# A change to a kernel

A Trainium2 kernel in raw Bass. Each change is traced through the code before it is run; then its result is given, and at the end why.

## The inputs

From the reference program:

~~~python
kernel_name = 'mk_vit_tower_cls_d2_tok_img768_r4_66144b'
~~~

The reference program's inputs, by name, type and shape:

~~~text
x: float32 [32, 3, 64, 64]
cls_tok: float32 [1, 1, 192]
L0_tok_W: float32 [192, 768]
L0_tok_b: float32 [192]
L0_attn_w_qkv: float32 [192, 576]
L0_attn_b_qkv: float32 [576]
L0_attn_w_l: float32 [12, 12]
L0_attn_b_l: float32 [12]
L0_attn_w_w: float32 [12, 12]
L0_attn_b_w: float32 [12]
L0_attn_w_proj: float32 [192, 192]
L0_attn_b_proj: float32 [192]
L0_ffn_norm_scale: float32 [192]
L0_ffn_gate_w: float32 [16, 192]
L0_ffn_gate_b: float32 [16]
L0_ffn_mlp1_w: float32 [16, 768, 192]
L0_ffn_mlp1_b: float32 [16, 768]
L0_ffn_mlp2_w: float32 [16, 192, 384]
L0_ffn_mlp2_b: float32 [16, 192]
L1_attn_Wb: float32 [192, 192]
L1_attn_bb: float32 [192]
L1_attn_Wd: float32 [192, 1]
L1_attn_bd: float32 [1]
L1_attn_Wi: float32 [192, 192]
L1_attn_bi: float32 [192]
L1_attn_gamma: float32 [192]
L1_attn_beta: float32 [192]
L1_ffn_router_w: float32 [192, 8]
L1_ffn_wi: float32 [8, 192, 768]
L1_ffn_wo: float32 [8, 768, 192]
~~~

## The kernel

This version passes the check below. Parts that the changes do not touch are left out, as marked.

~~~python
import math
from contextlib import ExitStack
import concourse.bass as bass
from concourse import mybir
F32 = mybir.dt.float32
F32R = mybir.dt.float32r
BF16 = mybir.dt.bfloat16
I32 = mybir.dt.int32
ALU = mybir.AluOpType
ACT = mybir.ActivationFunctionType
AX_X = mybir.AxisListType.X
IMAGES, PATCHES, DIM = 32, 16, 192
SEQ = PATCHES + 1
TOKENS = IMAGES * SEQ
IMG_TILE = 7
TILE = IMG_TILE * SEQ
NTILES = -(-IMAGES // IMG_TILE)
# ... lines 18 to 23 stand in the diff
HEADS, HDIM = 12, 16
HG = HEADS // 2
HROWS = HG * SEQ
HD = HG * HDIM
E0, F0, TOPK = 16, 384, 4
# ... lines 29 to 32 left out
C0, C1 = F0 // 128, F1 // 128
W1C = 768
W2C0, W2C1 = C0 * DIM, C1 * DIM
NBLK = DIM // 3
LIMIT = 7.0
EPS = 1e-5
PI = 3.14159265358979
TWO_PI_HI = 6.28125
TWO_PI_LO = 2 * PI - TWO_PI_HI
MAGIC = 12582912.0
def layout(blocks):
    at, out = 0, {}
# ... lines 45 to 55 left out
RW, RW_COLS = layout([
    ("ones", 128), ("bv", DIM), ("bw", HEADS * SEQ), ("b2", DIM)])
def build(nc, xp, tokw, rows, pk1, pk2, w0, w1, out):
    ctx = ExitStack()
    with ctx:
        def sb(name, shape, dt=F32, stack=ctx):
            return stack.enter_context(nc.sbuf_tensor(name, shape, dt))
# ... lines 63 to 69 stand in the diff
        xw = sb("xw", [128, NTILES, DIM])
        xt = sb("xt", [128, 2, TOKENS])
        stats = sb("stats", [128, NTILES, 6])
        mv = sb("mv", [128, NTILES, 2])
# ... lines 74 to 79 stand in the diff
        gmax = sb("gmax", [128, NTILES])
        gsum = sb("gsum", [128, NTILES])
        grec = sb("grec", [128, NTILES])
        gexp = sb("gexp", [128, NTILES, E0])
# ... lines 84 to 86 left out
        same = [sb(f"same{k}", [128, NTILES, E0]) for k in range(2)]
# ... lines 88 to 92 left out
        eps_col, half_pi_col = eps_t[:, 0:1], hpi_t[:, 0:1]
        comb_t = sb("comb_t", [16, TOKENS])
# ... lines 95 to 113 left out
        raw1 = [sb(f"raw1_{k}", [128, 2 * W1C]) for k in range(2)]
        raw2 = [sb(f"raw2_{k}", [128, W2C1]) for k in range(2)]
        w1_hi = [sb(f"w1_hi{k}", [128, 2 * W1C], F32R) for k in range(2)]
        w1_lo = [sb(f"w1_lo{k}", [128, 2 * W1C], F32R) for k in range(2)]
# ... lines 118 to 135 left out
        abd = [sb(f"abd{k}", [128, HEADS, TILE], stack=early) for k in range(3)]
        qd = sb("qd", [128, 2, IMAGES, HROWS], stack=early)
        early.close()
# ... lines 139 to 162 stand in the diff
        hid_lo = [sb(f"hid_lo{k}", [128, C0, TOKENS], F32R, stack=late) for k in range(2)]
        w2_hi = [sb(f"w2_hi{k}", [128, 2 * W2C1], F32R, stack=late) for k in range(2)]
        lin = sb("lin", [128, C0, TOKENS], stack=late)
        gact = sb("gact", [128, C0, TOKENS], stack=late)
        comb_bc = sb("comb_bc", [128, E0, TOKENS], stack=late)
        late.close()
        last = ExitStack()
# ... lines 170 to 172 left out
        xsrt = sb("xsrt", [128, 3, TOKENS + HALF], F32R, stack=last)
# ... lines 174 to 177 left out
        acc = gact
        rows_dram = nc.dram_tensor("rows_dram", (TOKENS, ROW), F32).ap()
        comb_dram = nc.dram_tensor("comb_dram", (E0, TOKENS), F32).ap()
        ps = ctx.enter_context(nc.psum_tensor("ps", [128, 8, 512], F32))
# ... lines 182 to 184 left out
        def p2(name, r=128):
            a, n = PK2[name]
            return pk2_sb[0:r, a:a + n]
# ... lines 188 to 191 left out
        def rw(name, r=1):
            a, n = RW[name]
            return rows_sb[0:r, a:a + n]
        def tile_cols(i):
            return slice(TILE * i, TILE * i + ROWS[i])
        tokw_in, rows_in, pk1_in, pk2_in, ident_in = (sem(n) for n in ("tokw_in", "rows_in", "pk1_in", "pk2_in", "ident_in"))
        xp_in = [sem(f"xp_in{i}") for i in range(NTILES)]
        cleared = sem("cleared")
        tok_mm, dve_step = sem("tok_mm"), sem("dve_step")
        ln = [dict(mean=sem(f"ln{k}_mean"), sd=sem(f"ln{k}_sd"), xn=sem(f"ln{k}_xn")) for k in range(5)]
        tr = [dict(mm=sem(f"tr{k}_mm"), act=sem(f"tr{k}_act"), dve=sem(f"tr{k}_dve")) for k in range(5)]
        qk_mm, q_ready, k_ready, v_mm, v_ready = (sem(n) for n in ("qk_mm", "q_ready", "k_ready", "v_mm", "v_ready"))
        qd_ready, sc_mm, sco_ready, mixes_ready, lg_mm, lg_ready = (sem(n) for n in (
            "qd_ready", "sc_mm", "sco_ready", "mixes_ready", "lg_mm", "lg_ready"))
        lg_shift, exp_ready, prob_ready = (sem(n) for n in ("lg_shift", "exp_ready", "prob_ready"))
        mix_mm, abd_ready, abd_act, proj_mm = (
            sem(n) for n in ("mix_mm", "abd_ready", "abd_act", "proj_mm"))
        rms_sd, rms_rs, scaled_ready, t_ready = (sem(n) for n in ("rms_sd", "rms_rs", "scaled_ready", "t_ready"))
        wq_split, p2_split, v_out, qkv_in, bv_in = (sem(n) for n in ("wq_split", "p2_split", "v_out", "qkv_in", "bv_in"))
        rt = [dict(mm=sem(f"rt{k}_mm"), shift=sem(f"rt{k}_shift"), exp=sem(f"rt{k}_exp")) for k in range(2)]
# ... lines 212 to 218 stand in the diff
               for k, names in enumerate((
                   ("w1_hi", "w1_lo", "w2_hi", "w2_lo", "up", "gact", "lin", "scaled", "clamp", "aval", "hid_hi", "hid_lo", "down"),
                   ("w1_hi", "w1_lo", "w2_hi", "w2_lo", "up", "hid_hi", "hid_lo", "down", "y_act", "y_dve")))]
        wall_mm, bvec_ready, dec_ready, inj_ready = (sem(n) for n in ("wall_mm", "bvec_ready", "dec_ready", "inj_ready"))
# ... lines 223 to 235 stand in the diff
        UP_BANKS = (0, 1, 2, 6)
        Y_BANKS = ((4, 5), (3, 7))
        FINAL_BANKS = (0, 1, 2, 6, 3)
# ... lines 239 to 245 stand in the diff
        ATTEND_BANKS = (0, 1, 2, 3, 4)
        PROJ_BANKS = (5, 6, 7, 0, 1)
        TURN_BANKS = {0: (0, 1, 2, 3, 4), 2: (2, 3, 4, 5, 6), 3: (1, 2, 3, 4, 5), 4: (5, 6, 7, 0, 1)}
        QKV_AT = slice(PK1["wqkv_a"][0], PK1["wqkv_b"][0] + 3 * DIM)
        QKV_TAIL = slice(PK1["wqkv_b"][0], QKV_AT.stop)
# ... lines 251 to 267 left out
        def _(sp):
            sp.dma_start(tokw_sb[:], tokw.rearrange("p (c d) -> p c d", d=DIM)).then_inc(tokw_in, 16)
            for i in range(NTILES):
                cols = slice(PIXC * TILE * i, PIXC * (TILE * i + ROWS[i]))
                sp.dma_start(xp_sb[:, cols], xp[:, cols]).then_inc(xp_in[i], 16)
            sp.dma_start(pk1_sb[:, QKV_AT.start:QKV_TAIL.start], pk1[:, QKV_AT.start:QKV_TAIL.start]).then_inc(qkv_in, 16)
            for half in (slice(0, KB), slice(KB, 128)):
# ... lines 275 to 281 stand in the diff
            for half in (slice(0, KB), slice(KB, 128)):
                sp.dma_start(pk2_sb[half, SPLIT2_TAIL], pk2[0:KB, SPLIT2_TAIL]).then_inc(pk2_in, 16)
            def load1(layer, dram, e, k):
                sp.dma_start(raw1[k][:], dram[bass.ds(e, 1), :, 0:2 * W1C].rearrange("a p c -> (a p) c"))\
                  .then_inc(layer["s"]["raw1"][k], 16)
# ... lines 287 to 323 left out
        def _(act):
            act.dma_start(ident[:], pk1[:, 0:128]).then_inc(ident_in, 16)
            def root(k, i):
                r = ROWS[i]
                act.wait_ge(ln[k]["mean"], i + 1)
                if k == 0 and i == 0:
                    act.wait_ge(cleared, CLEARED)
                act.activation(sd[0:r, i:i + 1], mv[0:r, i, 1:2], ACT.Sqrt, bias=eps_t[0:r, :]).then_inc(ln[k]["sd"], 1)
            def high_turned(k, i):
                act.wait_ge(tr[k]["mm"], i + 1)
                act.activation(xs[:, :, tile_cols(i)], ps[:, TURN_BANKS[k][i], 0:256].rearrange("p (c t) -> p c t", c=2)
                               [:, :, 0:ROWS[i]], ACT.Copy).then_inc(tr[k]["act"], 1)
# ... lines 336 to 441 left out
            def period0(p, k, pair, age, has_up, has_next):
# ... lines 443 to 484 left out
                if has_up:
# ... lines 486 to 489 left out
                    if age == 0:
                        gated(2)
                        split_w2_whole()
                        high(0, p, age > 0)
                    else:
                        high(0, p, age > 0)
                        gated(2)
# ... lines 497 to 504 stand in the diff
                    high_turned(3, i - 2)
            high_turned(3, 3)
            high_turned(3, 4)
            def wall_out(func, dst, n, half):
                bank, a = 2 * (n // 2) + half, 64 * (n % 2)
                act.wait_ge(wall_mm, bank // 2 + 1)
                return act.activation(dst, ps[a:a + 64, bank, 0:HALF], func, bias=p2("ball")[a:a + 64, n:n + 1])
# ... lines 512 to 553 stand in the diff
                act.activation(xcat[0:r, i, 0:DIM], xn[0:r, i, :], ACT.Copy).then_inc(cat_hi, 1)
            exps(1, E1)
            act.wait_ge(count_mm, 1)
            act.activation(counts[:], ps[0:E1 * NTILES, COUNT_BANK, 0:128], ACT.Copy).then_inc(count_out, 1)
            def sorted_out(half, c):
                act.wait_ge(sort_mm, half + 1)
# ... lines 560 to 583 left out
            def y_out(b):
                s = moe[1]
                to = 0 if b == 0 else act.value_load(offs[0:1, b:b + 1], min_val=0, max_val=TOKENS)
# ... lines 587 to 610 left out
        def _(pool):
            pool.memset(eps_t[:], EPS).then_inc(cleared, 1)
            pool.memset(eps2_t[:], EPS * EPS).then_inc(cleared, 1)
            pool.memset(hpi_t[:], PI / 2).then_inc(cleared, 1)
# ... lines 615 to 620 stand in the diff
            pool.iota(at_row[:], [[1, TOKENS]], base=0, channel_multiplier=0, allow_small_or_imprecise_dtypes=True)\
                .then_inc(pool_step, 1)
# ... lines 623 to 655 left out
            pool.dma_start(comb_dram[:, :], comb_t[:]).then_inc(comb_out, 16)
            pool.wait_ge(comb_out, 16)
            for n, (a, b) in enumerate(((1, 2), (2, 4), (4, E0))):
                pool.dma_start(comb_bc[:, a:b, :], comb_dram[a:b, :].rearrange("e t -> (e t)").partition_broadcast(128)
                               .rearrange("p (e t) -> p e t", t=TOKENS)).then_inc(comb_in[n], 16)
# ... lines 661 to 674 stand in the diff
                                        h[0:r, i, :], None).then_inc(rows_out, 16)
            pool.wait_ge(rows_out, 16 * NTILES)
            n = len(SORTED) - 1
            pool.dma_start(hsrt[:, 0:n, :], rows_dram[0:128 * n, :].rearrange("(c p) d -> p c d", p=128)).then_inc(hs_in, 16)
            pool.dma_start(hsrt[0:SORTED[n], n, :], rows_dram[128 * n:TOKENS, :]).then_inc(hs_in, 16)
# ... lines 680 to 685 left out
        def _(dve):
            own = [0]
            def mark(ins):
                own[0] += 1
                ins.then_inc(dve_step, 1)
            def then(ins):
                mark(ins)
                dve.wait_ge(dve_step, own[0])
            def row_stats(k, src, i):
                s, r = ln[k], ROWS[i]
                then(dve.bn_stats(stats[0:r, i, :], src[0:r, i, 0:DIM]))
                dve.bn_aggr(mv[0:r, i, :], stats[0:r, i, :]).then_inc(s["mean"], 1)
# ... lines 698 to 704 left out
            def low_turned(k, i):
                r, bank, cols = ROWS[i], TURN_BANKS[k][i], tile_cols(i)
                dve.wait_ge(tr[k]["act"], i + 1)
                dve.tensor_tensor(xa_lo[:, cols], ps[:, bank, 0:r], xs[:, 0, cols].bitcast(F32), ALU.subtract)\
                   .then_inc(tr[k]["dve"], 1)
                dve.tensor_tensor(xs[64:128, 1, cols], ps[64:128, bank, 128:128 + r], xs[64:128, 1, cols].bitcast(F32),
                                  ALU.subtract).then_inc(tr[k]["dve"], 1)
            def layer_norm(k, t, src, opened):
                for i in range(NTILES):
                    opened(i)
                    row_stats(k, src, i)
                    if i >= 1:
                        normalized(k, src, i - 1)
                    if i >= 3:
                        low_turned(t, i - 3)
                normalized(k, src, NTILES - 1)
                for i in range(2, NTILES):
                    low_turned(t, i)
# ... lines 723 to 842 left out
                dve.scalar_tensor_tensor(xw[0:r, i, :], h[0:r, i, 0:DIM], mv[0:r, i, 0:1], p2("scale", r), ALU.subtract, ALU.mult)\
# ... lines 844 to 881 left out
            def period0(p, k, pair, age, has_up, has_next):
# ... lines 883 to 906 left out
                def low_w1_half(n):
                    a, to = n * W1C, moe[0 if has_next else 1]
                    dve.wait_ge(s["up"], 6 * p)
                    dve.wait_ge(to["w1_hi"], (2 * p + 2 if has_next else 2 * (1 - k)) + n + 1)
                    dve.tensor_tensor(w1_lo[1 - k][:, a:a + W1C], raw1[1 - k][:, a:a + W1C],
                                      w1_hi[1 - k][:, a:a + W1C].bitcast(F32), ALU.subtract).then_inc(to["w1_lo"], 1)
# ... lines 913 to 948 left out
                if has_up:
                    scaled(0, p)
                    low_w1_half(0)
# ... lines 952 to 960 stand in the diff
                    clamp(1, p)
                    value(1, p)
                    low(0, p, True)
            logits()
# ... lines 965 to 1059 stand in the diff
                    dve.tensor_tensor(xcat[0:r, i, to], xn[0:r, i, of], xcat[0:r, i, of].bitcast(F32), ALU.subtract)\
                       .then_inc(cat_lo, 1)
            each = [128, NTILES, E1]
            g, x, v = gl[:, :, 0:E1], gexp[:, :, 0:E1], same[0][:, :, 0:E1]
            dve.wait_ge(rt[1]["mm"], NTILES)
            bank = ps[:, 6, 0:NTILES * E1].rearrange("p (t e) -> p t e", e=E1)
# ... lines 1066 to 1134 left out
            def low_w1_half(b, n):
                s, k, a = moe[1], b % 2, n * W1C
                dve.wait_ge(s["up"], C1 * b - C1)
                dve.wait_ge(s["w1_hi"], 2 * b + n + 1)
                dve.tensor_tensor(w1_lo[k][:, a:a + W1C], raw1[k][:, a:a + W1C], w1_hi[k][:, a:a + W1C].bitcast(F32),
                                  ALU.subtract).then_inc(s["w1_lo"], 1)
# ... lines 1141 to 1169 left out
        def _(pe):
# ... lines 1171 to 1176 left out
            def norm_turned(k, t, i):
                pe.wait_ge(ln[k]["xn"], i + 1)
                turned(t, xn, i)
# ... lines 1180 to 1312 left out
            def up0(p, k, j, age):
                s = moe[0]
                if age or j > 1:
                    pe.wait_ge(s["lin" if j % 2 else "gact"], C0 * p + j // 2)
# ... lines 1317 to 1335 stand in the diff
                  .then_inc(s["down"], 1)
            def combine_rows():
                pe.wait_ge(comb_ready, 1)
                for i, r in enumerate(ROWS):
                    b, c = (0, 128 * i) if i < 4 else (1, 0)
                    pe.transpose(ps[0:E0, b, c:c + r], comb[0:r, i, :], ident[0:r, 0:r]).then_inc(ct_mm, 1)
            def broadcast_first():
                pe.wait_ge(ct_ready, 2)
                for hh in range(2):
# ... lines 1345 to 1350 stand in the diff
                    pe.wait_ge(s["w1_hi"], 2 * p + 2)
                    pe.wait_ge(s["w1_lo"], 2 * p + 2)
                for j in range(6):
                    if has_up:
# ... lines 1355 to 1398 stand in the diff
            slots = E1 * NTILES
            flat = hot[0:TILE].rearrange("p e t -> p (e t)")
            pe.wait_ge(hot_ready, 1)
            pe.matmul(ps[0:slots, COUNT_BANK, 0:128], flat, all_ones[0:TILE, :], start=True, stop=True, skip_group_check=True)\
# ... lines 1403 to 1405 left out
            pe.matmul(ps[0:128, PLACE_BANK, 0:slots], counts[:], later[0:slots, 0:slots], start=False, stop=True,
                      skip_group_check=True).then_inc(place_mm, 1)
            def sort(half):
                for i, r in enumerate(ROWS):
# ... lines 1410 to 1412 left out
                    for c in range(3):
                        ins = pe.matmul(ps[:, SORT_BANKS[half][c], 0:HALF], xcat[0:r, i, 128 * c:128 * c + 128],
                                        pick[0:r, i, half * HALF:(half + 1) * HALF], start=(i == 0), stop=(i == NTILES - 1),
                                        skip_group_check=True)
# ... lines 1417 to 1419 left out
            def up1(b, j, at):
                s, n, k = moe[1], C1 * b + j, b % 2
                x = [xsrt[:, c, at] for c in range(3)]
                hi, lo = w1_hi[k], w1_lo[k]
# ... lines 1424 to 1428 left out
            def down1(b, c):
# ... lines 1430 to 1432 left out
                main, tail, low = w[:, 0:128], w[:, 128:256], w[:, 256:384]
                hi, lo = (t[k][:].rearrange("p c t -> p (c t)")[:, c * HALF:(c + 1) * HALF] for t in (hid_hi, hid_lo))
# ... lines 1435 to 1474 left out
def lay_out(a):
# ... lines 1476 to 1482 left out
    def pack(where, cols, parts, n=128):
        out = np.zeros((n, cols), np.float32)
        for name, (at, width) in where.items():
# ... lines 1486 to 1499 left out
    rows = pack(RW, RW_COLS, {
        "ones": np.ones((1, 128), np.float32), "bv": bqkv[None, 2 * DIM:],
        "bw": np.repeat(a["L0_attn_b_w"], SEQ)[None], "b2": a["L0_ffn_mlp2_b"]}, 16)
# ... lines 1503 to 1505 left out
    at = np.arange(HROWS)
# ... lines 1507 to 1517 left out
    ball = np.concatenate([comps(a["L1_attn_bb"]), np.repeat(a["L1_attn_bd"], NBLK)[None], comps(a["L1_attn_bi"])], axis=1)
    ball = ball.reshape(7, NBLK).T
# ... lines 1520 to 1529 left out
    def expert_blocks(first, second):
        E, C = first.shape[0], second.shape[1] // 128
        tail = first[:, KA:DIM]
# ... lines 1533 to 1552 left out
~~~

## The check

Each version is built for the chip and then run in the instruction-level simulator with its race detector on. The run must end, and the outputs must be finite and agree with the reference within bounds. A version can fail by a data race, a semaphore race, a deadlock, NaN or inf, wrong values, a read of memory that it has not written, or a refusal by the build. The simulator fills memory that was never written with NaN and refuses most reads of bytes that still belong to an earlier tile.

## Change 1, to the kernel above

~~~diff
--- before.py
+++ after.py
@@ -18,6 +18,8 @@
 TILE_IMGS = [min(IMG_TILE, IMAGES - IMG_TILE * i) for i in range(NTILES)]
 ROWS = [n * SEQ for n in TILE_IMGS]
 HALF = TOKENS // 2
+PAD_A = IMAGES // 2 - 2 * IMG_TILE
+PAD_B = IMG_TILE - PAD_A
 KA, KB = 128, DIM - 128
 PIX = 768
 PIXC = PIX // 128
@@ -63,7 +65,7 @@
         def sem(name):
             return ctx.enter_context(nc.semaphore(name))
         pk2_sb = sb("pk2_sb", [128, PK2_COLS])
-        rows_sb = sb("rows_sb", [16, RW_COLS])
+        rows_sb = sb("rows_sb", [16, RW_COLS + KB])
         ident = sb("ident", [128, 128])
         h = sb("h", [128, NTILES, ROW])
         xn = sb("xn", [128, NTILES, DIM])
@@ -74,6 +76,7 @@
         sd = sb("sd", [128, NTILES])
         rstd = sb("rstd", [128, NTILES])
         rstd3 = sb("rstd3", [128, NTILES])
+        xn_off = sb("xn_off", [128, NTILES])
         rms = sb("rms", [128, NTILES])
         rrms = sb("rrms", [128, NTILES])
         gl = sb("gl", [128, NTILES, E0])
@@ -139,24 +142,25 @@
         scan = ExitStack()
         bvec = sb("bvec", [128, 3, HALF], stack=scan)
         bsq = sb("bsq", [128, 3, HALF], stack=scan)
-        bun = sb("bun", [128, 3, HALF], stack=scan)
-        qv = sb("qv", [128, 3, HALF], stack=scan)
-        dq = sb("dq", [128, 3, HALF], stack=scan)
-        wq = sb("wq", [128, 3, HALF], stack=scan)
-        qq = sb("qq", [128, 3, HALF], stack=scan)
-        qx = sb("qx", [128, 3, HALF], stack=scan)
+        cross = sb("cross", [128, 3, HALF], stack=scan)
+        fsq = sb("fsq", [128, 3, HALF], stack=scan)
+        fcross = sb("fcross", [128, 3, HALF], stack=scan)
+        gvec = sb("gvec", [128, 3, HALF], stack=scan)
         dec = sb("dec", [128, HALF], stack=scan)
-        norm = sb("norm", [128, HALF], stack=scan)
-        rnorm = sb("rnorm", [128, HALF], stack=scan)
+        nsq = sb("nsq", [128, HALF], stack=scan)
+        h_norm = sb("h_norm", [128, HALF], stack=scan)
+        rhalf = sb("rhalf", [128, HALF], stack=scan)
         half_ang = sb("half_ang", [128, HALF], stack=scan)
         turns = sb("turns", [128, HALF], stack=scan)
         habs = sb("habs", [128, HALF], stack=scan)
         sin_h = sb("sin_h", [128, HALF], stack=scan)
         cos_h = sb("cos_h", [128, HALF], stack=scan)
+        sinc = sb("sinc", [128, HALF], stack=scan)
+        f_sq = sb("f_sq", [128, HALF], stack=scan)
+        g_of = sb("g_of", [128, HALF], stack=scan)
+        cos_a = sb("cos_a", [128, HALF], stack=scan)
         rmat = sb("rmat", [128, SEQ, 3, 4, IMAGES // 2], stack=scan)
-        hs = sb("hs", [128, SEQ, 4, IMAGES // 2], stack=scan)
-        prod = sb("prod", [128, 3, 4, IMAGES // 2], stack=scan)
-        hz = sb("hz", [128, 3, TOKENS], stack=scan)
+        hs = sb("hs", [128, PAD_A + IMAGES // 2 + PAD_B, SEQ, 3], stack=scan)
         scan.close()
         late = ExitStack()
         hid_hi = [sb(f"hid_hi{k}", [128, C0, TOKENS], F32R, stack=late) for k in range(2)]
@@ -212,7 +216,7 @@
         comb_ready = sem("comb_ready")
         b1_ready, hx_ready, hb_ready = (sem(n) for n in ("b1_ready", "hx_ready", "hb_ready"))
         ct_mm, ct_ready, acc_ready, ot_mm = (sem(n) for n in ("ct_mm", "ct_ready", "acc_ready", "ot_mm"))
-        comb_out, bc_mm = sem("comb_out"), sem("bc_mm")
+        comb_out, bc_mm, acc_tail = sem("comb_out"), sem("bc_mm"), sem("acc_tail")
         comb_in = [sem(f"comb_in{k}") for k in range(3)]
         moe = [dict(raw1=[sem(f"m{k}_raw1_{j}") for j in range(2)], raw2=[sem(f"m{k}_raw2_{j}") for j in range(2)],
                     **{n: sem(f"m{k}_{n}") for n in names})
@@ -223,13 +227,13 @@
         nsq_ready, norm_ready, ang_ready, sin_ready = (
             sem(n) for n in ("nsq_ready", "norm_ready", "ang_ready", "sin_ready"))
         scan_step = [sem(f"scan_step{k}") for k in range(2)]
-        base2_ready, hz_act, hz_dve, ht_mm, ht_ready = (
-            sem(n) for n in ("base2_ready", "hz_act", "hz_dve", "ht_mm", "ht_ready"))
+        base2_ready, ht_mm = sem("base2_ready"), sem("ht_mm")
         cat_hi, cat_lo, hot_ready, count_mm, count_out, place_mm, pick_ready, sort_mm, xs_act, xs_dve = (
             sem(n) for n in ("cat_hi", "cat_lo", "hot_ready", "count_mm", "count_out", "place_mm", "pick_ready", "sort_mm",
                              "xs_act", "xs_dve"))
         offs_ready, row_ready, rows_out, hs_in, o_ready, pool_step = (
             sem(n) for n in ("offs_ready", "row_ready", "rows_out", "hs_in", "o_ready", "pool_step"))
+        shift4, habs_ready = sem("shift4"), sem("habs_ready")
         stored = sem("stored")
         SORT_BANKS = ((0, 1, 2), (3, 4, 5))
         COUNT_BANK, PLACE_BANK = 3, 7
@@ -239,7 +243,7 @@
         ACC_BANKS = (0, 1, 2, 3)
         OUT_BANKS = (4, 5, 6, 7, 0)
         QUARTERS = (0, 2, 1, 3)
-        CLEARED = 12
+        CLEARED = 13
         SCORE_BANKS = (5, 6, 7, 0)
         MIXED_BANKS = (1, 2, 3, 4)
         HEADS_BANKS = (5, 6, 7, 3, 4)
@@ -275,7 +279,7 @@
                 sp.dma_start(pk1_sb[half, QKV_TAIL], pk1[0:KB, QKV_TAIL]).then_inc(qkv_in, 16)
             sp.dma_start(pk1_sb[:, QKV_AT.stop:PK1_COLS], pk1[:, QKV_AT.stop:PK1_COLS]).then_inc(pk1_in, 16)
             sp.dma_start(bv_rows[:], rows[0:1, RW["bv"][0]:RW["bv"][0] + DIM].partition_broadcast(128)).then_inc(bv_in, 16)
-            sp.dma_start(rows_sb[:], rows).then_inc(rows_in, 16)
+            sp.dma_start(rows_sb[:, 0:RW_COLS], rows).then_inc(rows_in, 16)
             sp.dma_start(wmix[HROWS:HROWS + 1, 0].rearrange("p g n -> p (g n)"),
                          rows[0:1, RW["bw"][0]:RW["bw"][0] + HEADS * SEQ]).then_inc(rows_in, 16)
             sp.dma_start(pk2_sb[:, 0:SPLIT2_TAIL.start], pk2[:, 0:SPLIT2_TAIL.start]).then_inc(pk2_in, 16)
@@ -497,8 +501,9 @@
                         split_w2_whole()
             exps(0, E0)
             periods(act, E0, period0, 1)
-            act.wait_ge(moe[0]["down"], 6 * E0)
-            act.activation(acc[:, 0, :].rearrange("p (a b) -> p a b", a=2), ps[:, 0:2, 0:HALF], ACT.Copy).then_inc(acc_ready, 1)
+            for hh in range(2):
+                act.wait_ge(moe[0]["down"], 6 * E0 - 1 + hh)
+                act.activation(acc[:, 0, hh * HALF:(hh + 1) * HALF], ps[:, ACC_BANKS[hh], 0:HALF], ACT.Copy).then_inc(acc_ready, 1)
             for i in range(NTILES):
                 root(2, i)
                 if i >= 2:
@@ -512,42 +517,51 @@
             for c in range(3):
                 wall_out(ACT.Identity, bvec[0:64, c, :], c, 0).then_inc(bvec_ready, 1)
             act.wait_ge(nsq_ready, 1)
-            act.activation(norm[:], norm[:], ACT.Sqrt).then_inc(norm_ready, 1)
-            for half in range(2):
-                wall_out(ACT.Sigmoid, dec[64 * half:64 * half + 64, :], 3, half).then_inc(dec_ready, 1)
-            act.wait_ge(ang_ready, 2)
+            act.activation(h_norm[:], nsq[:], ACT.Sqrt, scale=0.25).then_inc(norm_ready, 1)
+            act.wait_ge(ang_ready, 1)
             act.activation(sin_h[:], half_ang[:], ACT.Sin).then_inc(sin_ready, 1)
+            act.activation(habs[:], half_ang[:], ACT.Abs).then_inc(habs_ready, 1)
+            act.wait_ge(habs_ready, 1)
             act.activation(cos_h[:], habs[:], ACT.Sin, scale=-1.0, bias=half_pi_col).then_inc(sin_ready, 1)
+            for hh in range(2):
+                wall_out(ACT.Sigmoid, dec[64 * hh:64 * hh + 64, :], 3, hh).then_inc(dec_ready, 1)
             halves = "p (b t) -> p b t"
-            for half in range(2):
+            for hh in range(2):
                 for c in range(2):
-                    bank, a, o = 4 + half, 64 * c, 64 * half
+                    bank, a, o = 4 + hh, 64 * c, 64 * hh
                     act.wait_ge(wall_mm, bank // 2 + 1)
                     act.activation(rmat[o:o + 64, :, c, 3, :].rearrange("p t b -> p b t"),
                                    ps[a:a + 64, bank, 0:HALF].rearrange(halves, t=SEQ), ACT.Identity,
                                    bias=p2("ball")[a:a + 64, 4 + c:5 + c]).then_inc(inj_ready, 1)
             act.wait_ge(wall_mm, 4)
-            for half in range(2):
-                act.activation(rmat[64 * half:64 * half + 64, :, 2, 3, :].rearrange("p t b -> p b t"),
-                               ps[0:64, 6 + half, 0:HALF].rearrange(halves, t=SEQ), ACT.Identity,
+            for hh in range(2):
+                act.activation(rmat[64 * hh:64 * hh + 64, :, 2, 3, :].rearrange("p t b -> p b t"),
+                               ps[0:64, 6 + hh, 0:HALF].rearrange(halves, t=SEQ), ACT.Identity,
                                bias=p2("ball")[0:64, 6:7]).then_inc(inj_ready, 1)
-            for chain in range(2):
-                act.wait_ge(scan_step[chain], 2 * SEQ - 2)
-            act.wait_ge(hx_ready, NTILES + 1)
-            for c in range(3):
-                act.activation(hz[0:64, c, 0:HALF].rearrange(halves, t=SEQ),
-                               hs[0:64, :, c, :].rearrange("p t b -> p b t"), ACT.Copy).then_inc(hz_act, 1)
-            for i, r in enumerate(ROWS):
-                act.wait_ge(ht_mm, i + 1)
-                act.activation(xw[0:r, i, :].rearrange("p (b c) -> p c b", c=3),
-                               ps[0:r, i, 0:DIM].rearrange("p (c b) -> p c b", c=3), ACT.Copy).then_inc(ht_ready, 1)
-            act.wait_ge(ln[3]["mean"], NTILES)
-            act.activation(sd[:], mv[:, :, 1], ACT.Sqrt, bias=eps_col).then_inc(ln[3]["sd"], 1)
-            for i in range(NTILES):
-                root(4, i)
-                if i >= 2:
-                    high_turned(4, i - 2)
+            def scaled_shifted(i):
+                r = ROWS[i]
+                act.wait_ge(shift4, i + 1)
+                act.activation(xn[0:r, i, :], h[0:r, i, 0:DIM], ACT.Identity, scale=rstd[0:r, i:i + 1], bias=xn_off[0:r, i:i + 1])\
+                   .then_inc(ln[4]["xn"], 1)
+            root(3, 0)
+            root(4, 0)
+            root(3, 1)
+            scaled_shifted(0)
+            root(4, 1)
+            root(3, 2)
+            high_turned(4, 0)
+            scaled_shifted(1)
+            root(4, 2)
+            root(3, 3)
+            high_turned(4, 1)
+            scaled_shifted(2)
+            root(4, 3)
+            root(3, 4)
+            high_turned(4, 2)
+            scaled_shifted(3)
+            root(4, 4)
             high_turned(4, 3)
+            scaled_shifted(4)
             high_turned(4, 4)
             for i, r in enumerate(ROWS):
                 act.wait_ge(ln[4]["xn"], i + 1)
@@ -615,6 +629,7 @@
             pool.memset(h[:], 0.0).then_inc(pool_step, 1)
             pool.wait_ge(pool_step, 1)
             pool.iota(h[:, :, DIM + 1].bitcast(I32), [[TILE, NTILES]], base=0, channel_multiplier=1).then_inc(cleared, 1)
+            pool.memset(rows_sb[:, RW_COLS:], 0.0).then_inc(cleared, 1)
             pool.memset(mv[:], 1.0).then_inc(cleared, 1)
             pool.memset(gl[:], 0.0).then_inc(cleared, 1)
             pool.memset(v_pad[:], 0.0).then_inc(cleared, 1)
@@ -661,14 +676,14 @@
             pool.wait_ge(ln[1]["xn"], NTILES)
             for i, r in enumerate(ROWS):
                 pool.tensor_tensor(h[0:r, i, 0:DIM], h[0:r, i, 0:DIM], xn[0:r, i, :], ALU.add).then_inc(hx_ready, 1)
-            pool.wait_ge(tr[3]["mm"], NTILES)
-            pool.memset(hz[:], 0.0).then_inc(hx_ready, 1)
-            pool.memset(xsrt[:, :, TOKENS:].bitcast(F32), 0.0).then_inc(cleared, 1)
             pool.wait_ge(ln[2]["xn"], NTILES)
             for i, r in enumerate(ROWS):
                 pool.tensor_tensor(h[0:r, i, 0:DIM], h[0:r, i, 0:DIM], xn[0:r, i, :], ALU.add).then_inc(hx_ready, 1)
-                pool.wait_ge(hx_ready, NTILES + 2 + i)
+                pool.wait_ge(hx_ready, NTILES + 1 + i)
                 pool.tensor_tensor(h[0:r, i, 0:DIM], h[0:r, i, 0:DIM], p2("beta", r), ALU.add).then_inc(base2_ready, 1)
+            for chain in range(2):
+                pool.wait_ge(scan_step[chain], 2 * SEQ - 2)
+            pool.memset(xsrt[:, :, TOKENS:].bitcast(F32), 0.0).then_inc(cleared, 1)
             pool.wait_ge(row_ready, 2)
             for i, r in enumerate(ROWS):
                 pool.indirect_dma_start(rows_dram[:, :], bass.IndirectOffsetOnAxis(ap=place_i[0:r, i:i + 1], axis=0),
@@ -952,9 +967,6 @@
                     clamp(0, p)
                     value(0, p)
                 low(2, p - 1, age > 1)
-                if not has_up:
-                    low_w1_half(0)
-                    low_w1_half(1)
                 if has_up:
                     scaled(1, p)
                     low_w1_half(1)
@@ -965,95 +977,137 @@
             largest()
             dve.wait_ge(b1_ready, 2)
             periods(dve, E0, period0, 1)
-            dve.wait_ge(moe[0]["down"], 6 * E0)
-            dve.tensor_copy(acc[:, 1, :].rearrange("p (a b) -> p a b", a=2), ps[:, 2:4, 0:HALF]).then_inc(acc_ready, 1)
+            for hh in range(2):
+                dve.wait_ge(moe[0]["down"], 6 * E0 - 1 + hh)
+                dve.tensor_copy(acc[:, 1, hh * HALF:(hh + 1) * HALF], ps[:, ACC_BANKS[2 + hh], 0:HALF]).then_inc(acc_tail, 1)
             def combined(i):
                 r = ROWS[i]
                 dve.wait_ge(ot_mm, i + 1)
                 dve.wait_ge(hx_ready, i + 1)
                 then(dve.tensor_tensor(h[0:r, i, 0:DIM], ps[0:r, OUT_BANKS[i], 0:DIM], h[0:r, i, 0:DIM], ALU.add))
             layer_norm(2, 3, h, combined)
-            mark(dve.memset(hs[:, :, 3, :], 1.0))
-            for c in range(3):
+            for n in range(2):
+                s, a = moe[1], n * W1C
+                dve.wait_ge(s["w1_hi"], 2 + n + 1)
+                dve.tensor_tensor(w1_lo[1][:, a:a + W1C], raw1[1][:, a:a + W1C], w1_hi[1][:, a:a + W1C].bitcast(F32),
+                                  ALU.subtract).then_inc(s["w1_lo"], 1)
+            mark(dve.memset(hs[:, 0:PAD_A], 0.0))
+            mark(dve.memset(hs[:, PAD_A + IMAGES // 2:], 0.0))
+            def bvec_out(c):
                 bank, a = 2 * (c // 2) + 1, 64 * (c % 2)
                 dve.wait_ge(wall_mm, bank // 2 + 1)
-                dve.tensor_scalar(bvec[64:128, c, :], ps[a:a + 64, bank, 0:HALF], p2("ball")[a:a + 64, c:c + 1], None,
-                                  ALU.add).then_inc(bvec_ready, 1)
-            dve.wait_ge(bvec_ready, 6)
-            then(dve.tensor_tensor(bsq[:], bvec[:], bvec[:], ALU.mult))
-            then(dve.tensor_tensor(norm[:], bsq[:, 0, :], bsq[:, 1, :], ALU.add))
-            dve.tensor_tensor(norm[:], norm[:], bsq[:, 2, :], ALU.add).then_inc(nsq_ready, 1)
+                mark(dve.tensor_scalar(bvec[64:128, c, :], ps[a:a + 64, bank, 0:HALF], p2("ball")[a:a + 64, c:c + 1], None, ALU.add))
+            def square(c):
+                dve.wait_ge(bvec_ready, c + 1)
+                mark(dve.tensor_tensor(bsq[:, 2 - c, :], bvec[:, c, :], bvec[:, c, :], ALU.mult))
+            bvec_out(0)
+            bvec_out(1)
+            dve.wait_ge(dve_step, own[0])
+            square(0)
+            square(1)
+            dve.wait_ge(dve_step, own[0])
+            mark(dve.tensor_tensor(nsq[:], bsq[:, 2, :], bsq[:, 1, :], ALU.add))
+            bvec_out(2)
+            dve.wait_ge(dve_step, own[0])
+            square(2)
+            dve.wait_ge(dve_step, own[0])
+            dve.scalar_tensor_tensor(nsq[:], nsq[:], 1e-16, bsq[:, 0, :], ALU.max, ALU.add).then_inc(nsq_ready, 1)
+            mark(dve.scalar_tensor_tensor(cross[:, 2, :], bvec[:, 0, :], -1.0, bvec[:, 1, :], ALU.mult, ALU.mult))
             dve.wait_ge(norm_ready, 1)
-            then(dve.tensor_scalar(norm[:], norm[:], 1e-8, None, ALU.max))
-            mark(dve.tensor_scalar(turns[:], norm[:], 0.25 / PI, MAGIC, ALU.mult, ALU.add))
-            then(dve.tensor_scalar(half_ang[:], norm[:], 0.5, None, ALU.mult))
+            then(dve.tensor_scalar(turns[:], h_norm[:], 0.5 / PI, MAGIC, ALU.mult, ALU.add))
             then(dve.tensor_scalar(turns[:], turns[:], MAGIC, None, ALU.subtract))
-            then(dve.scalar_tensor_tensor(half_ang[:], turns[:], -TWO_PI_HI, half_ang[:], ALU.mult, ALU.add))
+            then(dve.scalar_tensor_tensor(half_ang[:], turns[:], -TWO_PI_HI, h_norm[:], ALU.mult, ALU.add))
             then(dve.scalar_tensor_tensor(half_ang[:], turns[:], -TWO_PI_LO, half_ang[:], ALU.mult, ALU.add))
             dve.tensor_scalar(half_ang[:], half_ang[:], 3.1415925, -3.1415925, ALU.min, ALU.max).then_inc(ang_ready, 1)
-            dve.wait_ge(ang_ready, 1)
-            dve.scalar_tensor_tensor(habs[:], half_ang[:], -1.0, half_ang[:], ALU.mult, ALU.max).then_inc(ang_ready, 1)
-            then(dve.reciprocal(rnorm[:], norm[:]))
-            mark(dve.tensor_tensor(bun[:, 0, :], bvec[:, 2, :], rnorm[:], ALU.mult))
-            mark(dve.scalar_tensor_tensor(bun[:, 1, :], bvec[:, 1, :], -1.0, rnorm[:], ALU.mult, ALU.mult))
-            then(dve.tensor_tensor(bun[:, 2, :], bvec[:, 0, :], rnorm[:], ALU.mult))
+            then(dve.reciprocal(rhalf[:], h_norm[:]))
+            dve.wait_ge(sin_ready, 1)
+            mark(dve.scalar_tensor_tensor(cos_a[:], sin_h[:], -2.0, sin_h[:], ALU.mult, ALU.mult))
+            then(dve.tensor_tensor(sinc[:], sin_h[:], rhalf[:], ALU.mult))
+            mark(dve.tensor_tensor(f_sq[:], sinc[:], sinc[:], ALU.mult))
+            dve.wait_ge(sin_ready, 2)
+            mark(dve.tensor_tensor(g_of[:], sinc[:], cos_h[:], ALU.mult))
+            mark(dve.scalar_tensor_tensor(cross[:, 0, :], bvec[:, 1, :], -1.0, bvec[:, 2, :], ALU.mult, ALU.mult))
+            mark(dve.tensor_tensor(cross[:, 1, :], bvec[:, 0, :], bvec[:, 2, :], ALU.mult))
+            dve.wait_ge(dec_ready, 2)
+            dve.wait_ge(dve_step, own[0])
+            mark(dve.scalar_tensor_tensor(f_sq[:], f_sq[:], 0.5, dec[:], ALU.mult, ALU.mult))
+            mark(dve.tensor_tensor(g_of[:], g_of[:], dec[:], ALU.mult))
+            then(dve.scalar_tensor_tensor(cos_a[:], cos_a[:], 1.0, dec[:], ALU.add, ALU.mult))
             by = [128, 3, HALF]
-            dve.wait_ge(dec_ready, 2)
-            d2 = dec[:].unsqueeze(1).to_broadcast(by)
-            dve.wait_ge(sin_ready, 1)
-            then(dve.tensor_tensor(qv[:], bun[:], sin_h[:].unsqueeze(1).to_broadcast(by), ALU.mult))
-            then(dve.scalar_tensor_tensor(dq[:], qv[:], 2.0, d2, ALU.mult, ALU.mult))
-            mark(dve.tensor_tensor(qq[:], dq[:], qv[:], ALU.mult))
-            mark(dve.tensor_tensor(qx[:, 0:2, :], dq[:, 0:2, :], qv[:, 1:3, :], ALU.mult))
-            mark(dve.tensor_tensor(qx[:, 2, :], dq[:, 0, :], qv[:, 2, :], ALU.mult))
-            dve.wait_ge(sin_ready, 2)
-            mark(dve.tensor_tensor(wq[:], dq[:], cos_h[:].unsqueeze(1).to_broadcast(by), ALU.mult))
-            dve.wait_ge(dve_step, own[0] - 3)
-            then(dve.tensor_tensor(bsq[:], d2, qq[:], ALU.subtract))
-            def entry(o, c):
-                return rmat[:, :, o, c, :].rearrange("p t b -> p b t")
+            mark(dve.tensor_tensor(fcross[:], cross[:], f_sq[:].unsqueeze(1).to_broadcast(by), ALU.mult))
+            mark(dve.tensor_tensor(gvec[:], bvec[:], g_of[:].unsqueeze(1).to_broadcast(by), ALU.mult))
+            then(dve.tensor_tensor(fsq[:], bsq[:], f_sq[:].unsqueeze(1).to_broadcast(by), ALU.mult))
+            entries = rmat[:].rearrange("p t o c b -> p (o c) b t")
             def by_image(ap):
-                return ap.rearrange("p (b t) -> p b t", t=SEQ)
-            for o, (a, b) in enumerate(((1, 2), (2, 0), (0, 1))):
-                mark(dve.tensor_tensor(entry(o, o), by_image(bsq[:, a, :]), by_image(qq[:, b, :]), ALU.subtract))
-            for o, c, pair, w, op in ((0, 1, 0, 2, ALU.subtract), (0, 2, 2, 1, ALU.add), (1, 0, 0, 2, ALU.add),
-                                      (1, 2, 1, 0, ALU.subtract), (2, 0, 2, 1, ALU.subtract), (2, 1, 1, 0, ALU.add)):
-                mark(dve.tensor_tensor(entry(o, c), by_image(qx[:, pair, :]), by_image(wq[:, w, :]), op))
+                return ap.rearrange("p k (b t) -> p k b t", t=SEQ)
+            mark(dve.tensor_tensor(entries[:, 0:11:5], by_image(fsq[:]), cos_a[:].rearrange("p (b t) -> p b t", t=SEQ).unsqueeze(1)
+                                   .to_broadcast([128, 3, IMAGES // 2, SEQ]), ALU.add))
+            for at, parts, op in ((slice(1, 3), slice(0, 2), ALU.subtract), (slice(6, 7), slice(2, 3), ALU.subtract),
+                                  (slice(4, 9, 4), slice(0, 2), ALU.add), (slice(9, 10), slice(2, 3), ALU.add)):
+                mark(dve.tensor_tensor(entries[:, at], by_image(fcross[:, parts, :]), by_image(gvec[:, parts, :]), op))
+            QI = IMAGES // 4
+            def state(t, chain):
+                a = PAD_A + chain * QI
+                return hs[:, a:a + QI, t, :].rearrange("p b c -> p c b")
             dve.wait_ge(inj_ready, 6)
-            then(dve.tensor_copy(hs[:, 0, 0:3, :], rmat[:, 0, :, 3, :]))
-            QI = IMAGES // 4
+            for chain in range(2):
+                mark(dve.tensor_copy(state(0, chain), rmat[:, 0, :, 3, chain * QI:(chain + 1) * QI]))
+            dve.wait_ge(dve_step, own[0])
             for t in range(1, SEQ):
                 for chain in range(2):
                     im = slice(chain * QI, (chain + 1) * QI)
                     if t > 1:
                         dve.wait_ge(scan_step[chain], 2 * t - 2)
-                    dve.tensor_tensor(prod[:, :, :, im], rmat[:, t, :, :, im], hs[:, t - 1, :, im].unsqueeze(1)
-                                      .to_broadcast([128, 3, 4, QI]), ALU.mult).then_inc(scan_step[chain], 1)
+                    turn = rmat[:, t, :, 0:3, im]
+                    dve.tensor_tensor(turn, turn, state(t - 1, chain).unsqueeze(1).to_broadcast([128, 3, 3, QI]), ALU.mult)\
+                       .then_inc(scan_step[chain], 1)
                 for chain in range(2):
                     im = slice(chain * QI, (chain + 1) * QI)
                     dve.wait_ge(scan_step[chain], 2 * t - 1)
-                    dve.tensor_reduce(hs[:, t, 0:3, im], prod[:, :, :, im].rearrange("p o c b -> p o b c"), AX_X, ALU.add)\
+                    dve.tensor_reduce(state(t, chain), rmat[:, t, :, :, im].rearrange("p o c b -> p o b c"), AX_X, ALU.add)\
                        .then_inc(scan_step[chain], 1)
-            for chain in range(2):
-                dve.wait_ge(scan_step[chain], 2 * SEQ - 2)
-            dve.wait_ge(hx_ready, NTILES + 1)
-            for c in range(3):
-                dve.tensor_copy(by_image(hz[64:128, c, HALF:TOKENS]), hs[64:128, :, c, :].rearrange("p t b -> p b t"))\
-                   .then_inc(hz_dve, 1)
-            for i, r in enumerate(ROWS):
-                dve.wait_ge(ht_ready, i + 1)
-                row_stats(3, xw, i)
+            def states_normed(i):
+                r = ROWS[i]
+                dve.wait_ge(ht_mm, i + 1)
+                row_stats(3, ps, i)
                 dve.wait_ge(ln[3]["mean"], i + 1)
-                dve.scalar_tensor_tensor(xw[0:r, i, :], xw[0:r, i, :], mv[0:r, i, 0:1], p2("gamma", r), ALU.subtract,
+                dve.scalar_tensor_tensor(xw[0:r, i, :], ps[0:r, i, 0:DIM], mv[0:r, i, 0:1], p2("gamma", r), ALU.subtract,
                                          ALU.mult).then_inc(t_ready, 1)
-            dve.wait_ge(ln[3]["sd"], 1)
-            then(dve.reciprocal(rstd3[:], sd[:]))
             def summed(i):
                 r = ROWS[i]
+                dve.wait_ge(ln[3]["sd"], i + 1)
+                then(dve.reciprocal(rstd3[0:r, i:i + 1], sd[0:r, i:i + 1]))
                 dve.wait_ge(base2_ready, i + 1)
                 dve.wait_ge(t_ready, NTILES + i + 1)
                 then(dve.scalar_tensor_tensor(h[0:r, i, 0:DIM], xw[0:r, i, :], rstd3[0:r, i:i + 1], h[0:r, i, 0:DIM], ALU.mult, ALU.add))
-            layer_norm(4, 4, h, summed)
+                row_stats(4, h, i)
+            def shifted(i):
+                r = ROWS[i]
+                dve.wait_ge(ln[4]["sd"], i + 1)
+                then(dve.reciprocal(rstd[0:r, i:i + 1], sd[0:r, i:i + 1]))
+                dve.wait_ge(ln[4]["mean"], i + 1)
+                dve.scalar_tensor_tensor(xn_off[0:r, i:i + 1], mv[0:r, i, 0:1], -1.0, rstd[0:r, i:i + 1], ALU.mult, ALU.mult)\
+                   .then_inc(shift4, 1)
+            states_normed(0)
+            summed(0)
+            states_normed(1)
+            shifted(0)
+            summed(1)
+            states_normed(2)
+            shifted(1)
+            summed(2)
+            low_turned(4, 0)
+            states_normed(3)
+            shifted(2)
+            summed(3)
+            low_turned(4, 1)
+            states_normed(4)
+            shifted(3)
+            summed(4)
+            low_turned(4, 2)
+            shifted(4)
+            low_turned(4, 3)
+            low_turned(4, 4)
             for i, r in enumerate(ROWS):
                 dve.wait_ge(cat_hi, i + 1)
                 for to, of in ((slice(DIM, DIM + KB), slice(KA, DIM)), (slice(DIM + KB, 2 * DIM), slice(0, KA))):
@@ -1317,19 +1371,19 @@
                 col = (j // 2 + C0 * (j % 2)) * 128
                 by_halves([ps[:, 4 + 2 * (j % 2) + hh, 0:HALF] for hh in range(2)], w1_products(w1_hi[k], w1_lo[k], col))\
                     .then_inc(s["up"], 1)
-            def down0(e, k, j, first, last):
+            def down0(e, k, j, last):
                 s, c, hh = moe[0], j // 2, j % 2
                 cols = slice(hh * HALF, (hh + 1) * HALF)
                 w = w2_hi[k][:, c * 2 * DIM:(c + 1) * 2 * DIM]
                 main, tail, low = w[:, 0:128], w[:, 128:256], w[:, 256:384]
-                begin, end = first and c == 0, last and c == C0 - 1
+                end = last and c == C0 - 1
                 hi, lo = hid_hi[0][:, c, cols], hid_lo[0][:, c, cols]
                 pe.wait_ge(s["w2_hi"], e + 1)
                 pe.wait_ge(s["hid_hi"], C0 * e + c + 1)
-                pe.matmul(ps[:, ACC_BANKS[hh], 0:HALF], main, hi, start=begin, stop=False, skip_group_check=True)
+                pe.matmul(ps[:, ACC_BANKS[hh], 0:HALF], main, hi, start=False, stop=False, skip_group_check=True)
                 pe.wait_ge(s["w2_lo"], 2 * e + 2)
                 pe.matmul(ps[:, ACC_BANKS[hh], 0:HALF], low, hi, start=False, stop=False, skip_group_check=True)
-                pe.matmul(ps[:, ACC_BANKS[2 + hh], 0:HALF], tail, hi, start=begin, stop=False, skip_group_check=True)
+                pe.matmul(ps[:, ACC_BANKS[2 + hh], 0:HALF], tail, hi, start=False, stop=False, skip_group_check=True)
                 pe.wait_ge(s["hid_lo"], C0 * e + c + 1)
                 pe.matmul(ps[:, ACC_BANKS[hh], 0:HALF], main, lo, start=False, stop=end, skip_group_check=True)
                 pe.matmul(ps[:, ACC_BANKS[2 + hh], 0:HALF], tail, lo, start=False, stop=end, skip_group_check=True)\
@@ -1345,6 +1399,11 @@
                     ins = pe.matmul(ps[:, 2 + hh, 0:HALF], rw("ones"), comb_t[0:1, hh * HALF:(hh + 1) * HALF], start=True,
                                     stop=True, skip_group_check=True)
                 ins.then_inc(bc_mm, 1)
+            def bias_sums(n):
+                a = RW["b2"][0] + 128 * n
+                for hh in range(2):
+                    pe.matmul(ps[:, ACC_BANKS[2 * n + hh], 0:HALF], rows_sb[0:E0, a:a + 128], comb_t[:, hh * HALF:(hh + 1) * HALF],
+                              start=True, stop=False, skip_group_check=True)
             def period0(p, k, pair, age, has_up, has_next):
                 s = moe[0]
                 if has_up:
@@ -1355,44 +1414,65 @@
                         up0(p, k, j, age)
                     if age == 1 and j == 0:
                         pe.wait_ge(s["scaled"], C0)
+                        bias_sums(1)
                     if age:
-                        down0(p - 1, 1 - k, j, age == 1, not has_up)
+                        down0(p - 1, 1 - k, j, not has_up)
                     if age == 0 and j == 3:
                         combine_rows()
                     if age == 0 and j == 4:
                         broadcast_first()
+                        bias_sums(0)
             periods(pe, E0, period0, 1)
-            pe.wait_ge(acc_ready, 2)
-            for i, r in enumerate(ROWS):
-                at = ps[0:r, OUT_BANKS[i], :]
-                pe.matmul(at[:, 0:DIM], comb_t[:, tile_cols(i)], rw("b2", E0), start=True, stop=False, skip_group_check=True)
-                pe.matmul(at[:, 0:KA], acc[:, 0, tile_cols(i)], ident[:], start=False, stop=False, skip_group_check=True)
-                pe.matmul(at[:, KA:DIM], acc[:, 1, tile_cols(i)], p2("sel"), start=False, stop=True, skip_group_check=True)\
+            def summed_turned(i):
+                at = ps[0:ROWS[i], OUT_BANKS[i], :]
+                pe.wait_ge(acc_ready, 1 if i < 2 else 2)
+                pe.wait_ge(acc_tail, 1 if i < 2 else 2)
+                pe.transpose(at[:, 0:KA], acc[:, 0, tile_cols(i)], ident[:])
+                pe.matmul(at[:, KA:DIM], acc[:, 1, tile_cols(i)], p2("sel"), start=True, stop=True, skip_group_check=True)\
                   .then_inc(ot_mm, 1)
-            for i in range(NTILES):
-                norm_turned(2, 3, i)
+            summed_turned(0)
+            summed_turned(1)
+            summed_turned(2)
+            norm_turned(2, 3, 0)
+            summed_turned(3)
+            norm_turned(2, 3, 1)
+            summed_turned(4)
+            norm_turned(2, 3, 2)
+            norm_turned(2, 3, 3)
+            norm_turned(2, 3, 4)
             x_split(3)
             hi_a, hi_b, lo_a, lo_b = p2_parts("wall")
             for n in range(4):
                 w = slice(2 * n * NBLK, min(2 * n + 2, 7) * NBLK)
                 dsts = [ps[0:128, 2 * n + hh, 0:HALF] if n < 3 else ps[0:64, 6 + hh, 0:HALF] for hh in range(2)]
                 by_halves(dsts, products(hi_a[:, w], hi_b[:, w], lo_a[:, w], lo_b[:, w])).then_inc(wall_mm, 1)
-            pe.wait_ge(hz_act, 3)
-            pe.wait_ge(hz_dve, 3)
-            pe.wait_ge(hx_ready, NTILES + 1)
+            for chain in range(2):
+                pe.wait_ge(scan_step[chain], 2 * SEQ - 2)
             pe.wait_ge(inj_ready, 6)
-            for i, r in enumerate(ROWS):
-                a, b = tile_cols(i).start, tile_cols(i).stop
+            of_token = hs[:].rearrange("p i t c -> p (i t) c")
+            at0 = PAD_A * SEQ
+            def states_turned(i):
+                r, a, b = ROWS[i], tile_cols(i).start, tile_cols(i).stop
                 for c in range(3):
-                    at = ps[0:r, i, c * NBLK:(c + 1) * NBLK]
+                    to = ps[0:r, i, c:DIM:3]
                     if b <= HALF:
-                        ins = pe.transpose(at, hz[0:64, c, a:b], ident[0:64, 0:64])
+                        ins = pe.transpose(to, of_token[0:64, at0 + a:at0 + b, c], ident[0:64, 0:64])
                     elif a >= HALF:
-                        ins = pe.transpose(at, hz[64:128, c, a:b], ident[64:128, 64:128])
+                        ins = pe.transpose(to, of_token[64:128, at0 + a - HALF:at0 + b - HALF, c], ident[64:128, 64:128])
                     else:
-                        ins = pe.matmul(at, hz[:, c, a:b], p2("sel"), start=True, stop=True, skip_group_check=True)
+                        pe.matmul(to, of_token[0:64, at0 + a:at0 + b, c], ident[0:64, 0:64], start=True, stop=False,
+                                  skip_group_check=True)
+                        ins = pe.matmul(to, of_token[64:128, at0 + a - HALF:at0 + b - HALF, c], ident[64:128, 64:128], start=False,
+                                        stop=True, skip_group_check=True)
                 ins.then_inc(ht_mm, 1)
-            for i in range(NTILES):
+            states_turned(0)
+            states_turned(1)
+            states_turned(2)
+            norm_turned(4, 4, 0)
+            states_turned(3)
+            norm_turned(4, 4, 1)
+            states_turned(4)
+            for i in range(2, NTILES):
                 norm_turned(4, 4, i)
             x_split(4)
             route("rout", E1, 6, rt[1]["mm"])
~~~

### Trace

1. Hunks in order.
- PAD_A = 16-14 = 2, PAD_B = 5; HALF = 272.
- rows_sb grows by 64 columns; xn_off is new.
- Scan stack: new fcross, gvec, f_sq and others; hs becomes [128, 23, 17, 3]; prod and hz go.
- Semaphores: acc_tail, shift4, habs_ready added; hz_act, hz_dve, ht_ready dropped. CLEARED becomes 13. The rows load is narrowed.
- ACT: acc copied per half; norm, angle and dec reordered; root(3)/root(4)/scaled_shifted interleaved.
- Pool: rows_sb pad memset added, hz memset dropped, xsrt memset moved.
- DVE: low_w1_half of the last period moved; rotation algebra, scan and norms rewritten.
- PE: bias_sums seeds ACC_BANKS; summed_turned and states_turned are new.

2. Space. Old scan: 8·816 + 8·272 + 3264 + 1088 + 192 + 1632 = 14880 floats. New: 6·816 + 13·272 + 3264 + 1173 = 12869. Permanent growth is 256 + 20 bytes. The total cannot be formed from the printed lines; growth is small.

3. Is the pad written before `rows_sb[0:E0, a:a+128]` with a = b2+128? b2 is the last field, 192 wide, so the slice takes 64 bias columns and the 64 pad columns. Pool zeroes those with `.then_inc(cleared, 1)`; ACT waits `cleared, CLEARED` = 13 at its first root, and all PE work on normalized tokens descends from that. The DMA writes only 0:RW_COLS. Ordered.

4. bias_sums(0) writes banks 0 and 1 at period 0, j = 4. combine_rows used those banks; broadcast_first begins `pe.wait_ge(ct_ready, 2)`, so they are evacuated. bias_sums(1) takes banks 2 and 3, the broadcast banks, after `pe.wait_ge(s["scaled"], C0)`. Its start=True sets bits over all 128 partitions and columns 0:272, the exact area that every down0 now accumulates on with start=False. For the tail, rows 64..127 get zero bias, and "sel" folds the halves. Values agree with the old b2 matmul.

5. acc halves. Each j increments down once; 95 means j = 4 (c = 2, hh = 0) is done, so banks 0 and 2 are final while PE writes 1 and 3. summed_turned(0) and (1) read columns below 238 < 272 and wait 1 and 1; tiles 2..4 wait 2 and 2. Tile 4 goes to bank 0, already evacuated. norm_turned(2,3,0..2) writes banks 1, 2, 3, after the 2/2 waits. Banks 4 and 5 come after xn 4 and 5, hence after combined(0) and (1).

6. Does PE interleaving hang layer_norm(2)? DVE at i = 1 gives xn 1 with ot_mm 2 only, so norm_turned 0 proceeds and summed_turned(3) follows; at i = 2 it gives xn 2, then ot_mm 5 follows. low_turned(3,0), at i = 3, needs ACT after root(2,2), already served. No cycle.

7. Moved low W1 work. Old last period: p = 16, k = 0, so buffer 1 and `2*(1-k)+n+1` = 3, 4. The new code waits `2 + n + 1`, the same. The dropped `up` wait of 96 is covered by DVE's wait on down 96, since matmuls complete in program order. The count of moe[1]["w1_lo"] keeps its order.

8. hs pads alias late buffers. The memsets follow layer_norm(2), whose combined(4) waited ot_mm 5, so PE is done with acc; comb_bc was consumed before down 96.

9. Algebra. h_norm = |b|/2; sinc = sin/h_norm; f = ½·sinc²·dec equals 2s²·dec/|b|²; g = sinc·cos equals sinθ/|b|; cos_a = (1-2s²)·dec. With u = (b2, -b1, b0), bsq[2-c] gives u². Entries 0, 5, 10 are the diagonal. Entries 1, 2 take cross 0, 1 minus g·b0, g·b1; 6 takes cross 2 minus g·b2; 4, 8, 9 add. This matches every old (o, c, pair, w, op) row.

10. Ordering there: square waits bvec_ready c+1 and, for the upper half, dve_step. nsq waits before the in-place max/add. dec_ready and a dve_step wait precede the f_sq, g_of and cos_a products; each `then` closes all earlier marks. habs waits on its own semaphore before cos_h. ACT's bvec, nsq, sin, dec order never needs a later DVE signal.

11. Scan, t = 1: state 0 copies and rmat entries are closed by `dve.wait_ge(dve_step, own[0])`. The product overwrites c 0:3 in place; c = 3 holds the injection, covered by inj_ready 6. The reduce waits 2t-1 = 1; t = 2 waits 2; t = 16 waits 30, then 31; the final value is 32 = 2·SEQ-2. Free dimensions are 3·3·8 and 3·8·4, three each.

12. states_turned tile 2: a = 238, b = 357. Lower half starts at 34+238 = 272 (image slot 16), two real images then five zero pads; upper starts at 34+238-272 = 0, two zero pads then five images. All 119 positions are written. Start then accumulate per c; the next c's start clears bits only, leaving finished data.

13. Those two K = 64 matmuls sit on rows 0-63 and 64-127 and write one bank. The Trainium skill's PSUM page says writes from different row tiles into one bank × quadrant collide if concurrent. Both are in one queue, and matmuls complete in order, but start times of different row groups may overlap. Whether the simulator raises this is not shown. It stays a possible fault, not a certain one.

14. Banks 0..4 at states_turned: wall readers signalled through dec_ready, inj_ready and bvec before scan_step 32. norm_turned(4,4,i) takes 5, 6, 7, 0, 1; bank 0 needs xn 4, long after states_normed(0) read it.

15. Tail chain. DVE shifted(1) needs root(4,1), which ACT reaches after scaled_shifted(0), released by shifted(0). low_turned(4,0) needs high_turned(4,0), which needs PE past states 2 and xn 1: present. sn3 needs PE past norm_turned 0: present. shifted(4) needs root(4,4) after scaled_shifted(3): present. high_turned(4,3) precedes scaled_shifted(4) and needs only xn 4. No cycle. sd[i] is read into rstd3 before mean 4 is signalled; mv[i] is overwritten only after sd 3.

16. Pool. Its hx_ready waits become NTILES+1+i = 6..10, matching 5 + i + 1 now that the hz increment is gone, and the printed waiters on NTILES+1 are removed. The xsrt tail memset now runs beside PE's hs reads. Its offset is not printed, but the old memset was unordered against every scan write, so a clean old run puts the tail outside the old 14880 floats, which contain the new 12869.

17. Weighing: no certain fault was met. The riskiest access is the two-row-tile accumulation into bank 2; same-queue matmul completion order is what closes it, not fully on the chip. The pad reads are closed by the two hs memsets. The forecast is a pass, with a bank conflict as the main alternative.

Verdict before the run: it passes the check (chance of passing: 74 in 100).

### Result

The version failed with a data race.

~~~text
PsumBankConflict: PSUM bank conflict (core 0): PE WRITE(ps) and the earlier PE WRITE(ps) both use PSUM bank 2, partitions 0-31, and nothing orders them: the earlier instruction is PE instruction #1825 and engine PE is only synchronized with PE instructions through #1818. PSUM collision: two Tensor Engine matmuls from different row tiles (stationary operands at SBUF partitions 0 and 64, tiling mode 64x128) write the same PSUM bank quadrant (partitions 0-118 and 0-118) without ordering. The PE array runs different row tiles of one tiling mode concurrently; on trn2 this is NRT error 1004 (PSUM_COLLISION) at 4 or more fp32 columns per matmul and silently wrong sums at 1-2 columns.
Prior Instruction I-3952 :  PE Matmult out=[dt.float32@ps_set+1024:[[4096, 119], [3, 64]]] in=[dt.float32@ident_set:[[128, 64], [1, 64]], dt.float32@hs_set+816:[[1173, 64], [3, 119]]] start_tensor_calc=True stop_tensor_calc=False tile_size=(64, 128) tile_position=(0, 0) 
Current Instruction I-3953 :  PE Matmult out=[dt.float32@ps_set+1024:[[4096, 119], [3, 64]]] in=[dt.float32@ident_set+8256:[[128, 64], [1, 64]], dt.float32@hs_set+75072:[[1173, 64], [3, 119]]] start_tensor_calc=False stop_tensor_calc=True tile_size=(64, 128) tile_position=(64, 0) 
Prior Instruction Traceback:
  File
~~~

## Trying a fix

Step 13 found this fault. I-3952 and I-3953 are tile 2's matmuls for c = 0, at row tiles 0 and 64, both writing bank 2, partitions 0-118. The repair must order every row-tile switch there; the next c switches back. The traceback is cut.

~~~diff
--- before.py
+++ after.py
@@ -228,5 +228,5 @@
             sem(n) for n in ("nsq_ready", "norm_ready", "ang_ready", "sin_ready"))
         scan_step = [sem(f"scan_step{k}") for k in range(2)]
-        base2_ready, ht_mm = sem("base2_ready"), sem("ht_mm")
+        base2_ready, ht_mm, ht_low = (sem(n) for n in ("base2_ready", "ht_mm", "ht_low"))
         cat_hi, cat_lo, hot_ready, count_mm, count_out, place_mm, pick_ready, sort_mm, xs_act, xs_dve = (
             sem(n) for n in ("cat_hi", "cat_lo", "hot_ready", "count_mm", "count_out", "place_mm", "pick_ready", "sort_mm",
@@ -1461,8 +1461,12 @@
                         ins = pe.transpose(to, of_token[64:128, at0 + a - HALF:at0 + b - HALF, c], ident[64:128, 64:128])
                     else:
-                        pe.matmul(to, of_token[0:64, at0 + a:at0 + b, c], ident[0:64, 0:64], start=True, stop=False,
-                                  skip_group_check=True)
-                        ins = pe.matmul(to, of_token[64:128, at0 + a - HALF:at0 + b - HALF, c], ident[64:128, 64:128], start=False,
-                                        stop=True, skip_group_check=True)
+                        ins = pe.matmul(to, of_token[0:64, at0 + a:at0 + b, c], ident[0:64, 0:64], start=(c == 0), stop=False,
+                                        skip_group_check=True)
+                if a < HALF < b:
+                    ins.then_inc(ht_low, 1)
+                    pe.wait_ge(ht_low, 1)
+                    for c in range(3):
+                        ins = pe.matmul(ps[0:r, i, c:DIM:3], of_token[64:128, at0 + a - HALF:at0 + b - HALF, c],
+                                        ident[64:128, 64:128], start=False, stop=True, skip_group_check=True)
                 ins.then_inc(ht_mm, 1)
             states_turned(0)
~~~

All three row-tile-0 matmuls finish before the wait on ht_low passes, so one switch remains and it is ordered. Only c = 0 starts, clearing bank 2; c = 1 and 2 find clear bits on their own columns and overwrite, then the upper halves add. ht_mm still rises once per tile. New risks are one more semaphore and the shared written bits. A hidden later fault, in the normalization tail or the moved xsrt memset, weighs more. Chance of passing: 77 in 100.

The patched version passed the check.

The run confirms that ordering the tile's low-row matmuls before its high-row ones clears the conflict, with the right values; the patched version was not run on a chip. The patch cures the fault. It gives up the forbidden overlap of row tiles and the separate `start=True` of each `c`, nothing else of the change. The single start and the wait were tested only together. No other printed place shows the slip.

## Why change 1 failed

The deciding rule is on the Trainium skill's PSUM page, and the message repeats it: different row tiles may not access one PSUM bank at the same time, and software must synchronize them. Queue order does not do that. Before the change, this tile used one K = 128 matmul with `p2("sel")` per component, so there was only one row tile. A chip would be harmed too: these outputs are wide enough for the collision error.

The trace in hindsight. Step 13 found the exact pair and the rule, then left it "a possible fault, not a certain one". Step 17 leaned on "same-queue matmul completion order". Completion order says nothing about overlap: the Trainium skill's TensorE page says that matmuls in distinct row groups run concurrently, about 4 ns apart. The printed `else` branch had no wait, which was enough to forecast a failure.

Step 12's "clears bits only, leaving finished data" was true of data. Had the repair kept `start=True` for each `c` while grouping the low-row matmuls, later starts would have cleared the earlier components' bits, and the high-row products would have overwritten them.

Step 16 infers the `xsrt` placement from a clean old run under the race detector, which is indirect evidence: the declaration is printed, but lines 170 to 172, which stand before it and bear on its offset, are left out.

To carry over. When a change makes matmuls of different row tiles of one tiling mode, here with operands that start at SBUF partitions 0 and 64, write the same PSUM bank and quadrant, whether or not they accumulate, check that a wait or an explicit drain orders each switch from one row tile to the other; completing in order does not keep row tiles apart.
